# A change to a kernel

A Trainium2 kernel in Tile. Each change is traced through the code before it is run; then its result is given, and at the end why.

## The inputs

From the reference program:

~~~python
kernel_name = 'mk_decoder_postln_d2_seqx_r8_a44d4e'
~~~

The reference program's inputs, by name, type and shape:

~~~text
x: float32 [32, 128, 128]
ctx_1024: float32 [32, 128, 128]
mask_BxS2_bk0: bool [32, 128]
mask_Bx1xSxS2_ik1: int32 [32, 1, 128, 128]
L0_attn_Wk: float32 [128, 128]
L0_attn_Wv: float32 [128, 128]
L0_attn_Wr: float32 [128, 128]
L0_attn_Wo: float32 [128, 128]
L0_attn_spatial_decay: float32 [128]
L0_attn_spatial_first: float32 [128]
L0_attn_mix_k: float32 [128]
L0_attn_mix_v: float32 [128]
L0_attn_mix_r: float32 [128]
L0_xattn_sa_wq: float32 [128, 1024]
L0_xattn_sa_wk: float32 [128, 1024]
L0_xattn_sa_wv: float32 [128, 1024]
L0_xattn_sa_wo: float32 [1024, 128]
L0_xattn_sa_bo: float32 [128]
L0_xattn_ca_wq: float32 [128, 1024]
L0_xattn_ca_wk: float32 [128, 1024]
L0_xattn_ca_wv: float32 [128, 1024]
L0_xattn_ca_wo: float32 [1024, 128]
L0_xattn_ca_bo: float32 [128]
L0_xattn_ln1_g: float32 [128]
L0_xattn_ln1_b: float32 [128]
L0_xattn_ln2_g: float32 [128]
L0_xattn_ln2_b: float32 [128]
L0_xattn_ln3_g: float32 [128]
L0_xattn_ln3_b: float32 [128]
L0_xattn_fc1_w: float32 [128, 512]
L0_xattn_fc1_b: float32 [512]
L0_xattn_fc2_w: float32 [512, 128]
L0_xattn_fc2_b: float32 [128]
L0_ffn_norm_weight: float32 [128]
L0_ffn_gate_w: float32 [8, 128]
L0_ffn_w1: float32 [8, 256, 128]
L0_ffn_b1: float32 [8, 256]
L0_ffn_w2: float32 [8, 128, 256]
L0_ffn_b2: float32 [8, 128]
L1_attn_Wq: float32 [128, 128]
L1_attn_bq: float32 [128]
L1_attn_Wk: float32 [128, 128]
L1_attn_bk: float32 [128]
L1_attn_Wv: float32 [128, 128]
L1_attn_bv: float32 [128]
L1_attn_Wo: float32 [128, 128]
L1_attn_bo: float32 [128]
L1_xattn_Wq: float32 [128, 128]
L1_xattn_bq: float32 [128]
L1_xattn_Wk: float32 [128, 128]
L1_xattn_bk: float32 [128]
L1_xattn_Wv: float32 [128, 128]
L1_xattn_bv: float32 [128]
L1_xattn_Wo: float32 [128, 128]
L1_ffn_gate_w: float32 [8, 128]
L1_ffn_w1: float32 [8, 128, 448]
L1_ffn_w2: float32 [8, 448, 128]
L1_ffn_w3: float32 [8, 128, 448]
~~~

## The kernel

This version passes the check below. Parts that the changes do not touch are left out, as marked.

~~~python
from contextlib import ExitStack
import numpy as np
import concourse.bass as bass
import concourse.tile as tile
from concourse import mybir
from concourse.masks import make_identity
F32 = mybir.dt.float32
FR = mybir.dt.float32r
BF = mybir.dt.bfloat16
U8 = mybir.dt.uint8
I32 = mybir.dt.int32
AF = mybir.ActivationFunctionType
ALU = mybir.AluOpType
AX = mybir.AxisListType
PSUM = bass.MemoryType.PSUM
NEG = -3.4028234663852886e38
G = 4
GT = G * 128
SHIFT = {1: 0, 2: 0, 3: 4, 4: 0, 5: -24, 6: 8, 7: 0}
CUTS = 2
CAP = 40
W8 = 7
V9 = 5
WV = 24
VT = 15 * 9 + WV
BUFS = dict(big=5, v=8, qk=3, e=6, pt=4, xs=4, cs=5, xb=2, msk=2, res=2, x=4)
TAG = dict(y="x", rres="res", wstage="xs", sx="xs", sc="cs", mask0="msk", v="v", qk="qk", e="e", p="pt",
           o="big", sxb="xb", sres="res", ctx="res", fx="xs", fxb="v", fh="big", fres="res", x1="x", fres2="res", lt="res",
           mt="res", acc="xb", ct8="msk", mh="v", mres="res", parts="qk", stack="big", ob="v", ax="cs", at="pt", ar="pt",
           ap="e", ok="pt", ares="cs", oT="v", xwo="pt", mi="xb", m="msk", cx="xs", cc="v", xt="pt", xr="v", xp="e",
           xres="cs", pre="big", turn="xs", turnw="v", kT="xs", kh="x", kl="cs", hot="xs", d="big", w="e", hh="e", hl="qk",
           w2="pt", eo="big", kres="v", mx0="xs", mx1="cs", s0="msk", s1="xb", x="x")
BANKS = dict(mm=3, S=2, PT=2, PV=1)
BANK = dict(xT="PT", rproj="mm", rout="mm", vproj="mm", q="mm", k="mm", scores="S", pT="PT", pv="PV",
            oproj="mm", fc1="mm", fc2="S", logits="mm", logitsT="PT", cT="PT", hid="mm", outp="S", b2="PT", bank="PV",
            v9="mm", rope="mm", cross0="mm", cross1="S", mrow="PT", norm="PT", oT="S", aout="PT", one="mm", silu0="mm",
            silu1="S", xout="PT", turn="PT", turnw="PT", count="PT", disp0="S", disp1="mm", h1="mm", h3="S", h13="mm", eo="PT",
            eo0="PT", comb="mm")
L5 = dict(load=-2, pre=0, route=0, hid=4, outp=5, turn=5, post=6, done=7)
L6 = dict(pre=0, rope=2, v=3, part=5, spill=12, take=16, smax=19, mrow=19, mread=4, probs=29, values=30,
          norm=32, oproj=34, done=38)
L7 = dict(pre=1, one=2, v=3, part=4, spill=9, mask=13, take=13, probs=14, values=16, oproj=18, ln=22, done=24)
L8 = dict(pre=3, logit=4, route=8, load=7, start=11)
FC = dict(load=-11, pre=-10, fc1=-8, fc2=-7, post=-6, done=-5)
AHEAD = {2: 8, 3: 32, 4: 24, 5: 20, 6: 40, 7: 164}
DRAIN = 3
LAG = dict(pre=1, proj=2, v0=2, v1=6, scores=3, pv=6, oproj=7)
class Later:
    def __init__(self, get):
        self.get = get
    def __getitem__(self, k):
        return self.get()[k]
class Net:
    def __init__(self, ctx, tc, a, ngroups):
        self.ctx, self.tc, self.nc, self.a, self.ng = ctx, tc, tc.nc, a, ngroups
        nc = self.nc
        self.cst = ctx.enter_context(tc.tile_pool(name="cst", bufs=1))
        self.wp = ctx.enter_context(tc.tile_pool(name="wp", bufs=1))
        self.ps = ctx.enter_context(tc.tile_pool(name="ps", bufs=1, space=PSUM))
        self.sm = ctx.enter_context(tc.tile_pool(name="sm", bufs=3))
        self.dp = ctx.enter_context(tc.tile_pool(name="dp", bufs=1, space=bass.MemoryType.DRAM))
        self.hand = {}
        self.toturn, self.topv = [], []
        self.last = self.seen = self.pvz = self.dst = self.spare = self.spare2 = None
        self.wk = ctx.enter_context(tc.tile_pool(name="wk", bufs=1))
        self.ident = self.cst.tile([128, 128], F32, name="ident")
        make_identity(nc, self.ident)
        self.identb = self.cst.tile([128, 128], BF, name="identb")
        nc.gpsimd.tensor_copy(self.identb, self.ident)
        self.mhalf = self.cst.tile([128, G], F32, name="mhalf")
        nc.gpsimd.memset(self.mhalf, -0.5)
        self.rev = self.cst.tile([128, 8], F32, name="rev")
        nc.gpsimd.iota(self.rev, [[-1, 8]], base=8, channel_multiplier=0,
                       allow_small_or_imprecise_dtypes=True)
    def pst(self, use):
        tag = BANK[use]
        return self.ps.tile([128, 512], F32, name=tag, tag=tag, bufs=BANKS[tag])
    def t(self, use, shape=None, dt=F32, p=128):
        tag = TAG[use]
        return self.wk.tile([p] + (shape or [GT]), dt, name=tag, tag=tag, bufs=BUFS[tag])
    def tok(self, tag):
        return self.t(tag, [G, 128])
    def row(self, key, n=128, pool=None):
        t = (pool or self.cst).tile([128, n], F32, name="row_" + key)
        self.nc.sync.dma_start(out=t, in_=self.a[key].partition_broadcast(128))
        return t
    def col(self, key, n=1, pool=None):
        t = (pool or self.cst).tile([128, n], F32, name="col_" + key)
        self.nc.sync.dma_start(out=t, in_=self.a[key])
        return t
    def w8(self, dt=F32):
        return self.wp.tile([128, 2064], dt, name="w8", tag="w8", bufs=W8)
    def load(self, dst, key, lo=0):
        n = dst.shape[-1]
        self.nc.sync.dma_start(out=dst, in_=self.a[key][:, lo:lo + n])
        return dst
    def halves(self, st, hi, lo):
        self.nc.scalar.copy(hi, st)
        self.nc.gpsimd.tensor_tensor(lo, st, hi.bitcast(F32), ALU.subtract)
    def split_slab(self, key, lo=0, n=1024, t=None):
        if t is None:
            t = self.w8(FR)
        hi, lw = t[:, 0:n], t[:, n:2 * n]
        for c in range(0, n, 512):
            m = min(512, n - c)
            st = self.wp.tile([128, 512], F32, name="wst", tag="wst", bufs=1)[:, :m]
            self.nc.sync.dma_start(out=st, in_=self.a[key][:, lo + c:lo + c + m])
            self.halves(st, hi[:, c:c + m], lw[:, c:c + m])
        return hi, lw
    def split(self, src, tag):
        nc = self.nc
        hi, lo = self.t(tag, dt=FR), self.t(tag, dt=FR)
        nc.scalar.copy(hi, src)
        nc.vector.tensor_tensor(lo, src, hi.bitcast(F32), ALU.subtract)
        return hi, lo
    def mm3(self, out, wh, wl, xh, xl):
        mm = self.nc.tensor.matmul
        mm(out=out, lhsT=wh, rhs=xh, start=True, stop=False)
        mm(out=out, lhsT=wh, rhs=xl, start=False, stop=False)
        mm(out=out, lhsT=wl, rhs=xh, start=False, stop=True)
    def block(self, calls, *waits):
        tc = self.tc
        def mm(out, lhsT, rhs, more):
            if more is None:
                return self.nc.tensor.transpose(out, lhsT, rhs)
            return self.nc.tensor.matmul(out=out, lhsT=lhsT, rhs=rhs, **more)
        dep = lambda i, of, kind: tc.add_manual_dep(
            i, of.name, mybir.DependencyInfo(kind, mybir.DependencyReason.DATA), reason="block")
        for n, (out, w, x, more) in enumerate(calls):
            if n == 0:
                i = mm(out, w, x, more)
                for z in waits:
                    dep(i.ins, z.ins, mybir.DependencyClass.Sync)
            else:
                with tc.high_priority():
                    i = mm(out, w, x, more)
            if self.last is not None:
                dep(i.ins, self.last.ins, mybir.DependencyClass.NoSync)
            self.last = i
    def joint(self, first=(), *waits, hold=True):
        turn = self.toturn.pop(0) if self.toturn and len(self.toturn) >= (2 if hold else 1) else None
# ... lines 142 to 147 left out
        if val:
            waits.append(val[0])
            values = val[1]()
        self.block(first + turns + values, *waits)
        if turn:
            turn[2]()
        if val:
            val[2]()
    def half_turns(self, pts, es):
        calls = []
        for h in range(2):
            for b in range(G):
                for z in range(2):
                    r = slice(z * 64, z * 64 + 64)
                    calls.append((pts[z][:, (h * G + b) * 64:(h * G + b) * 64 + 64], es[h][r, b * 128:(b + 1) * 128],
                                  self.ident[r, r], None))
        return calls
    def getx(self, g):
        x = self.tok("x")
        self.nc.sync.dma_start(out=x, in_=self.src[g])
        return x
    def putx(self, g, x, final=False, queue=None):
        if final:
            d = self.a["out"][g * G:(g + 1) * G].rearrange("b s d -> s b d")
        else:
            self.stage[g] += 1
            d = self.src[g] = self.dp.tile([128, G, 128], F32, name=f"x{self.stage[g]}_{g}")
        (queue or self.nc.sync).dma_start(out=d, in_=x)
    def xT_ps(self, x):
        t = self.pst("xT")
        for b in range(G):
            self.nc.tensor.transpose(t[:, b * 128:(b + 1) * 128], x[:, b, :], self.ident)
        return t
    def ln(self, r, eps, gb=None, act=False):
        nc = self.nc
        R = range(r.shape[1])
        st = self.sm.tile([128, G, 6], F32, name="bst")
        mv = self.sm.tile([128, G, 2], F32, name="bmv")[:, 0:len(R)]
# ... lines 186 to 190 left out
        if act:
            nm = self.sm.tile([128, G], F32, name="bnm")
            nc.gpsimd.tensor_tensor(nm, mv[:, :, 0], rs, ALU.mult)
            nc.gpsimd.tensor_scalar(nm, nm, -1.0, 0.0, ALU.mult, ALU.add)
        def apply(x=None):
            if x is None:
                x = self.tok("y")
            for b in R:
                if act:
                    nc.scalar.activation(x[:, b, :], r[:, b, :], AF.Identity, bias=nm[:, b:b + 1], scale=rs[:, b:b + 1])
                elif gb is None:
                    nc.vector.tensor_scalar(x[:, b, :], r[:, b, :], mv[:, b, 0:1], rs[:, b:b + 1],
# ... lines 203 to 208 left out
    def rsq(self, v, eps):
        nc = self.nc
        n = v.shape[1]
        t = self.sm.tile([128, G], F32, name="rsqv")[:, 0:n]
        nc.gpsimd.tensor_scalar(t, v, float(eps), 1.0, ALU.add, ALU.mult)
        rs = self.sm.tile([128, G], F32, name="rsq")[:, 0:n]
        nc.gpsimd.tensor_tensor(rs, t, self.mhalf[:, 0:n], ALU.pow)
        return rs
    def rwkv_setup(self):
# ... lines 218 to 224 left out
        self.rone = self.cst.tile([128, 3], F32, name="rone")
        nc.vector.tensor_scalar(self.rone, v[:, 0:3], -1.0, 1.0, ALU.mult, ALU.add)
        self.ru = self.cst.tile([128, 1], F32, name="ru")
        nc.vector.tensor_scalar(self.ru, v[:, 4:5], 1.0 / 128, None, ALU.mult)
        ew = self.cst.tile([128, 1], F32, name="ew")
        nc.scalar.activation(ew, v[:, 3:4], AF.Exp, scale=1.0 / 128)
        self.ewt = t[:, 0:516].rearrange("p (b s) -> p b s", b=G)
        nc.vector.memset(self.ewt, 0.0)
        nc.vector.tensor_scalar(self.ewt[:, :, 1:129], self.ewt[:, :, 1:129], ew, None, ALU.add)
    def rwkv_parts(self, g, done, cuts=1):
        nc, a = self.nc, self.a
        st = {}
# ... lines 237 to 239 left out
        C = [slice(c * n, c * n + n) for c in range(cuts)]
        fl = lambda t: t.rearrange("p b s -> p (b s)")
        def some(*names):
            t = self.w8()
            for i, m in enumerate(names):
                st[m] = r3(t[:, i * 516:i * 516 + (516 if m in ("zb", "za", "sb", "sa") else GT)])
        def load(c):
            src = a["xT"].rearrange("d (b s) -> d b s", s=128)[:, g * G:(g + 1) * G, :]
            if c.start == 0:
                some("xT", "xx", "er", "v")
            xT, xx = st["xT"][:, c], st["xx"][:, c]
            nc.gpsimd.memset(xx[0:32, :, 0:1], 0.0)
            nc.gpsimd.memset(xx[32:64, :, 127:128], 0.0)
            nc.sync.dma_start(out=xT, in_=src[:, c])
            nc.sync.dma_start(out=xx[64:128], in_=src[64:128, c])
            nc.sync.dma_start(out=xx[0:32, :, 1:128], in_=src[0:32, c, 0:127])
            nc.sync.dma_start(out=xx[32:64, :, 0:127], in_=src[32:64, c, 1:128])
        def mix(c):
            if c.start == 0:
                some("m0", "m1", "m2", "eku")
            xT, xx = st["xT"][:, c], st["xx"][:, c]
            eng.tensor_tensor(xx, xx, xT, ALU.subtract)
            for i in range(3):
                nc.vector.scalar_tensor_tensor(st[f"m{i}"][:, c], xx, self.rone[:, i:i + 1], xT, ALU.mult, ALU.add)
        def proj(c):
# ... lines 265 to 269 left out
            for i in range(3):
# ... lines 271 to 273 left out
                if i == 0:
                    nc.scalar.activation(zb[:, :, 1:129], p, AF.Exp)
                    nc.scalar.activation(st["eku"][:, c], p, AF.Exp, bias=self.ru)
                elif i == 1:
                    nc.scalar.copy(st["v"][:, c], p)
                else:
                    nc.scalar.activation(st["er"][:, c], p, AF.Exp, scale=-1.0)
        def scan(c):
            nc.vector.tensor_tensor(st["za"][:, c, 1:129], st["zb"][:, c, 1:129], st["v"][:, c], ALU.mult)
            for z in "ba":
                nc.vector.tensor_tensor_scan(fl(st["s" + z][:, c]), fl(self.ewt[:, c]), fl(st["z" + z][:, c]), 0.0,
                                             ALU.mult, ALU.add)
        def ratio(c):
            if c.start == 0:
                st["x"] = self.getx(g)
            v, eku = st["v"][:, c], st["eku"][:, c]
            eng.tensor_tensor(v, eku, v, ALU.mult)
            eng.tensor_tensor(v, v, st["sa"][:, c, 0:128], ALU.add)
            eng.tensor_tensor(eku, eku, st["sb"][:, c, 0:128], ALU.add)
            nc.vector.scalar_tensor_tensor(eku, st["er"][:, c], 1.0, eku, ALU.add, ALU.mult)
            nc.vector.reciprocal(eku, eku)
            eng.tensor_tensor(v, v, eku, ALU.mult)
        def out(c):
            if c.start == 0:
                st["r"] = self.tok("rres")
            o = self.pst("rout").rearrange("p (b d) -> p b d", d=128)
            for b in range(G)[c]:
                nc.tensor.matmul(out=o[:, b, :], lhsT=st["v"][:, b, :], rhs=self.rw[:, 384:512], start=True, stop=True)
            r = st["r"][:, c]
            nc.vector.tensor_tensor(r, o[:, c], st["x"][:, c], ALU.add)
            st["ln", c.start] = self.ln(r, 1e-5)
        def post(c):
            if c.start == 0:
                st["y"] = self.tok("y")
            st["ln", c.start](st["y"][:, c])
            if c.stop == G:
                done(st["y"])
                self.x1[g] = self.src[g]
                if cuts > 1:
                    self.hand[g] = st["y"]
# ... lines 314 to 336 left out
    def xattn_units(self, g, getw, kv, done):
        nc = self.nc
        w = Later(getw)
        st = {}
        def load():
            st["x"] = self.hand.pop(g) if g in self.hand else self.getx(g)
            if kv:
                st["c"] = self.ctx_load(g)
            st["mu"] = self.sm.tile([128, GT], U8, name="mu8", bufs=1)
            nc.sync.dma_start(out=st["mu"], in_=self.a["mask0"][g * GT:(g + 1) * GT].partition_broadcast(128))
        def pre():
            st["xh"], st["xl"] = self.split(self.xT_ps(st.pop("x")), "sx")
            st["kh"], st["kl"] = self.split(st.pop("c"), "sc") if kv else (st["xh"], st["xl"])
            msk = self.t("mask0")
            nc.gpsimd.tensor_scalar(msk, st.pop("mu"), NEG, 0.0, ALU.mult, ALU.add)
            st["msk"] = msk
            st["v"] = {}
        def vproj(half, b):
            f = slice(half * 512, half * 512 + 512)
            t = slice(b * 128, (b + 1) * 128)
            vp = self.pst("vproj")
            self.mm3(vp, st["kh"][:, t], st["kl"][:, t], w["wv"][0][:, f], w["wv"][1][:, f])
            v = self.t("v")
            (nc.scalar.copy if b % 2 else nc.vector.tensor_copy)(v, vp)
            st["v"][half, b] = v
        def proj(p):
            f = slice(p * 128, (p + 1) * 128)
            qp = self.pst("q")
            self.mm3(qp, w["wq"][0][:, f], w["wq"][1][:, f], st["xh"], st["xl"])
            qk = self.t("qk", [2, GT])
            qt, kt = qk[:, 0, :], qk[:, 1, :]
            nc.scalar.copy(qt, qp)
            kp = self.pst("k")
            self.mm3(kp, w["wk"][0][:, f], w["wk"][1][:, f], st["kh"], st["kl"])
            nc.vector.tensor_copy(kt, kp)
            st["q", p] = qt, kt
        def scores(p):
# ... lines 374 to 384 left out
            for h in range(2):
                e = self.t("e")
                mx = self.sm.tile([128, G], F32, name="mx")
                nm = self.sm.tile([128, G], F32, name="nm")
                su = self.sm.tile([128, G], F32, name="su")
                ri = self.sm.tile([128, G], F32, name="ri")
# ... lines 391 to 395 left out
                for b in range(G):
                    t = slice(b * 128, (b + 1) * 128)
                    nc.scalar.activation(e[:, t], e[:, t], AF.Exp, bias=nm[:, b:b + 1], scale=0.125,
                                         accum_out=su[:, b:b + 1])
                nc.vector.reciprocal(ri, su)
# ... lines 401 to 404 left out
            def turns():
                pts.extend(self.pst("pT") for _ in range(2))
                return self.half_turns(pts, es)
            def copies():
                ts = [self.t("p") for _ in range(2)]
                for h in range(2):
                    for z in range(2):
                        d = ts[h].rearrange("p (b z i) -> p b z i", z=2, i=64)[:, :, z, :]
                        s_ = pts[z][:, h * 256:h * 256 + 256].rearrange("p (b i) -> p b i", i=64)
                        last = (nc.vector.tensor_copy if h else nc.scalar.copy)(d, s_)
                self.topv.append((last, lambda: pv(p, lambda h, b: ts[h][:, b * 128:b * 128 + 128]), lambda: keep(p)))
            self.toturn.append((i, turns, copies))
        def pv(p, pt):
            o = st["o", p] = self.pst("pv")
            calls = []
            for b in range(G):
                t = slice(b * 128, (b + 1) * 128)
                for h in range(2):
                    c = (p % 4) * 128 + h * 64
                    calls.append((o[h * 64:h * 64 + 64, t], st["v"][p // 4, b][:, c:c + 64], pt(h, b),
                                  dict(start=True, stop=True)))
            return calls
        def keep(p):
            o = st.pop(("o", p))
            if p % 4 == 0:
                st["ot", p // 4] = self.t("o", [4, GT])
            ot = st["ot", p // 4][:, p % 4, :]
            if p % 2 == 0:
                nc.scalar.copy(ot, o)
            else:
                nc.vector.tensor_copy(ot, o)
            if p == 7:
                st["all"] = True
        def again():
            st["x"] = self.getx(g)
        def bias():
            x = st.pop("x")
            st["xb"] = self.tok("sxb")
            nc.gpsimd.tensor_tensor(st["xb"], x, w["bo"].unsqueeze(1).to_broadcast([128, G, 128]), ALU.add)
        def oproj():
            o = self.pst("oproj").rearrange("p (b d) -> p b d", d=128)
            for b in range(G):
                for p in range(8):
                    nc.tensor.matmul(out=o[:, b, :], lhsT=st["ot", p // 4][:, p % 4, b * 128:(b + 1) * 128],
                                     rhs=w["wo"][:, p * 128:(p + 1) * 128], start=p == 0, stop=p == 7)
            res = self.tok("sres")
            nc.vector.tensor_tensor(res, o, st["xb"], ALU.add)
            st["ln"] = self.ln(res, 1e-5, w["gb"])
        units = []
        for p in range(8):
            u = [(LAG["proj"], lambda p=p: proj(p)), (LAG["scores"], lambda p=p: scores(p))]
            if kv and g == self.ng - 1 and p > 7 - DRAIN:
                u.append((LAG["scores"] + DRAIN, lambda: self.joint(hold=False)))
            if p == 0:
# ... lines 459 to 469 left out
    def ctx_load(self, g):
        t = self.t("ctx")
        self.nc.sync.dma_start(out=t, in_=self.a["ctxT"][:, g * GT:(g + 1) * GT])
        return t
    def fc_w(self):
        w = {"gb": (self.row("ln3_g"), self.row("ln3_b"))}
        self.wx = self.w8(FR)
        w["f1"] = self.split_slab("fc1_w", 0, 512, self.wx)
        w["f2"] = self.load(self.w8()[:, 0:512] if self.spare2 is None else self.spare2, "fc2_w")
        w["b1"] = self.col("fc1_b", 4)
        w["b2"] = self.row("fc2_b")
        return w
# ... lines 482 to 484 left out
        st = {}
        def load():
            st["x"] = self.getx(g)
        def pre():
            x = st["x"]
            st["xh"], st["xl"] = self.split(self.xT_ps(x), "fx")
            xb = self.tok("fxb")
            nc.gpsimd.tensor_tensor(xb, x, w["b2"].unsqueeze(1).to_broadcast([128, G, 128]), ALU.add)
            st["xb"] = xb
        def fc1(f):
            c = slice(f * 128, (f + 1) * 128)
            hp = self.pst("fc1")
            self.mm3(hp, w["f1"][0][:, c], w["f1"][1][:, c], st["xh"], st["xl"])
            if f == 0:
                st["h"] = self.t("fh", [4, GT])
            nc.scalar.activation(st["h"][:, f, :], hp, AF.Gelu, bias=w["b1"][:, f:f + 1])
        def fc2():
            o = self.pst("fc2").rearrange("p (b d) -> p b d", d=128)
            for b in range(G):
                for f in range(4):
                    nc.tensor.matmul(out=o[:, b, :], lhsT=st["h"][:, f, b * 128:(b + 1) * 128],
                                     rhs=w["f2"][:, f * 128:(f + 1) * 128], start=f == 0, stop=f == 3)
            res = self.tok("fres")
            nc.vector.tensor_tensor(res, o, st["xb"], ALU.add)
            st["ln"] = self.ln(res, 1e-5, w["gb"])
            st["x1"] = self.tok("x1")
            nc.sync.dma_start(out=st["x1"], in_=self.x1[g])
        def post():
            res = self.tok("fres2")
            nc.vector.tensor_tensor(res, st["ln"](), st["x1"], ALU.add)
            st["ln"] = self.ln(res, 1e-5)
        return [load, pre] + [lambda f=f: (fc1(f), fc1(f + 1)) for f in (0, 2)] + [fc2, post,
                                                                                         lambda: done(st["ln"]())]
    def top2(self, v):
# ... lines 519 to 523 left out
        for i in range(2):
            m = sm.tile([128, 2 * G], F32, name=f"t_m{i}")[:, 0:n]
            nc.vector.reduce_max(m, v, AX.X)
            eq = sm.tile([128, 2 * G, 8], F32, name="t_eq", bufs=2)[:, 0:n]
            nc.vector.tensor_tensor(eq, v, m.unsqueeze(2).to_broadcast(e8), ALU.is_equal)
            nc.vector.tensor_tensor(eq, eq, rev, ALU.mult)
            c = sm.tile([128, 2 * G], F32, name="t_c")[:, 0:n]
            nc.vector.reduce_max(c, eq, AX.X)
            o = sm.tile([128, 2 * G, 8], F32, name=f"t_oh{i}", bufs=2)[:, 0:n]
# ... lines 533 to 535 left out
            if i == 0:
                v2 = sm.tile([128, 2 * G, 8], F32, name="t_v2", bufs=1)[:, 0:n]
# ... lines 538 to 540 left out
    def logits(self, gw, xh, xl, lg):
        nc = self.nc
        lp = self.pst("logits")
        self.mm3(lp[0:8, :], gw[0], gw[1], xh, xl)
        lt = self.t("lt", p=8)
        nc.scalar.copy(lt, lp[0:8, :])
        tp = self.pst("logitsT")
        for b in range(G):
            nc.tensor.transpose(tp[:, b * 8:b * 8 + 8], lt[:, b * 128:(b + 1) * 128], self.ident[0:8, 0:8])
        nc.vector.tensor_copy(lg, tp[:, 0:G * 8].rearrange("p (b e) -> p b e", e=8))
    def gate_w(self, key):
        nc = self.nc
        t = self.col(key, 8)
        hi = self.cst.tile([128, 8], FR, name=key + "h")
        lo = self.cst.tile([128, 8], FR, name=key + "l")
        nc.vector.tensor_copy(hi, t)
        nc.vector.tensor_tensor(lo, t, hi.bitcast(F32), ALU.subtract)
        return hi, lo
    def moe_w(self):
        w = {}
        w["w1"] = [self.split_slab("moe_w1", i * 1024) for i in range(2)]
        w["w2"] = None
        w["b1"] = self.col("moe_b1", 16)
        w["nw"] = self.col("moe_nw", 1)
        w["g"] = self.gate_w("moe_gate")
        w["b2"] = self.cst.tile([8, 128], F32, name="moe_b2")
        self.nc.sync.dma_start(out=w["b2"], in_=self.a["moe_b2"])
        return w
    def moe_units(self, g, getw, done):
        nc, sm = self.nc, self.sm
        w = Later(getw)
        st = {}
        def load():
            st["x"] = self.getx(g)
        def pre():
            x = st.pop("x")
            ss = sm.tile([128, G], F32, name="ss")
# ... lines 578 to 580 left out
            v = sm.tile([128, G], F32, name="rsqv")
            nc.gpsimd.tensor_scalar(v, ss, 1.0 / 128, 1e-6, ALU.mult, ALU.add)
            rs = sm.tile([128, G], F32, name="rsq")
# ... lines 584 to 588 left out
            tl = self.t("mx1" if g % 2 else "mx0", dt=FR)
            nc.scalar.activation(th, tp, AF.Copy, scale=w["nw"])
            nc.vector.scalar_tensor_tensor(tl, tp, w["nw"], th.bitcast(F32), ALU.mult, ALU.subtract)
            st["t"] = th, tl
# ... lines 593 to 595 left out
        def route():
            lg = sm.tile([128, G, 8], F32, name="lg")
            self.logits(w["g"], *st["t"], lg)
            (o1, o2), (m1, m2) = self.top2(lg)
            d = sm.tile([128, G], F32, name="d")
            nc.vector.tensor_tensor(d, m1, m2, ALU.subtract)
            th = sm.tile([128, G], F32, name="th")
            nc.scalar.activation(th, d, AF.Tanh, scale=0.5)
            p = sm.tile([128, 2, G], F32, name="p")
            nc.vector.tensor_scalar(p[:, 0, :], th, 0.5, 0.5, ALU.mult, ALU.add)
            nc.vector.tensor_scalar(p[:, 1, :], th, -0.5, 0.5, ALU.mult, ALU.add)
            c = sm.tile([128, G, 8], F32, name="c")
# ... lines 608 to 611 left out
        def turn_c():
            c = st["c"]
            tp = self.pst("cT")
            for b in range(G):
                nc.tensor.transpose(tp[0:8, b * 128:(b + 1) * 128], c[:, b, :], self.ident)
            ct = self.t("ct8", p=8)
            nc.scalar.copy(ct, tp[0:8, :])
            st["ct"] = ct
        def hid(e):
            hs = []
            for i in range(2):
                k = e * 2 + i
                hi, lo = w["w1"][k // 8]
                f = slice(k % 8 * 128, k % 8 * 128 + 128)
                hp = self.pst("hid")
                self.mm3(hp, hi[:, f], lo[:, f], *st["t"])
                h = self.t("mh")
                nc.scalar.activation(h, hp, AF.Gelu, bias=w["b1"][:, k:k + 1])
                hs.append(h)
            st["h", e] = hs
        def outp(e):
            hs = st.pop(("h", e))
            o = self.pst("outp").rearrange("p (b d) -> p b d", d=128)
            acc, c = st["acc"], st["c"]
            for b in range(G):
                for i in range(2):
                    k = e * 2 + i
                    nc.tensor.matmul(out=o[:, b, :], lhsT=hs[i][:, b * 128:(b + 1) * 128],
                                     rhs=w["w2"][:, k * 128:k * 128 + 128], start=i == 0, stop=i == 1)
            for b in range(G):
                nc.vector.scalar_tensor_tensor(acc[:, b, :], o[:, b, :], c[:, b, e:e + 1], acc[:, b, :],
                                               ALU.mult, ALU.add)
        def post():
            o = self.pst("b2").rearrange("p (b d) -> p b d", d=128)
            for b in range(G):
                nc.tensor.matmul(out=o[:, b, :], lhsT=st["ct"][:, b * 128:(b + 1) * 128], rhs=w["b2"],
                                 start=True, stop=True)
            res = self.tok("mres")
            nc.vector.tensor_tensor(res, o, st["acc"], ALU.add)
            st["ln"] = self.ln(res, 1e-5)
# ... lines 652 to 660 left out
    def parts3(self, q, p, r, rev=False):
        nc = self.nc
        i, j, k = p[::-1] if rev else p
        nc.gpsimd.tensor_scalar(i, q, 1.0, 0.0, ALU.mult, ALU.add)
        nc.gpsimd.tensor_tensor(r, q, i, ALU.subtract)
        nc.gpsimd.tensor_scalar(j, r, 1.0, 0.0, ALU.mult, ALU.add)
        nc.gpsimd.tensor_tensor(k, r, j, ALU.subtract)
    def scratch(self, k):
        if self.dst is None:
            self.dst = []
            for i in range(3):
                d = self.dp.tile([64, 2, 8, 2, GT], BF, name=f"d_st{i}")
                self.nc.sync.dma_start(out=d[48:64], in_=self.a["pad_bf"])
                self.dst.append(d)
        return self.dst[k % 3]
    def parts(self):
        return self.t("parts", [3, 2, GT], BF)
    def spill(self, k, p):
        dma = self.nc.sync.dma_start
        d = self.scratch(k)
        rows = lambda lo, n: d[lo * 8:(lo + n) * 8].rearrange("(a d) r q z t -> (d r q) a z t", d=8)
        dma(out=rows(0, 3), in_=p)
        for z in range(2):
            dma(out=rows(3, 2)[:, :, z, :], in_=p[:, z:z + 2, z, :])
        dma(out=rows(5, 1)[:, 0], in_=p.rearrange("p a z t -> p (a z) t")[:, 0:6:5, :])
        return d
    def stack(self, d, h, slab=False):
        if slab:
            s = self.wp.tile([128, 4128], BF, name="w8", tag="w8", bufs=W8)
            s = s[:, 0:8 * GT].rearrange("p (q z t) -> p q z t", q=8, z=2)
        else:
            s = self.t("stack", [8, 2, GT // 2], BF)
        for par in range(2):
            self.nc.sync.dma_start(out=s[par * 64:par * 64 + 64], in_=d[:, par, :, :, h * 256:h * 256 + 256])
        return s
    def pad9(self):
        self.v9 = []
        t = self.w8()
        self.more9(t[:, 768:2064])
        return t[:, 0:768]
    def more9(self, t):
        for k in range(min(t.shape[1] // VT, V9 * G - len(self.v9))):
            c = t[:, k * VT:k * VT + VT]
            v = c[:, 0:144].rearrange("p (h c) -> p h c", c=9)
            self.nc.gpsimd.memset(v[:, :, 8:9], 1.0)
            self.nc.gpsimd.memset(c[:, 144:VT], 0.0)
            self.v9.append((v, c))
    def values9(self, j, v, ps, ob, last):
        nc = self.nc
        pq = j % 2
        o = self.bank()
        calls = []
        for par in range(2):
            c = (pq * 2 + par) * 128
            for k in range(4):
                h = 2 * (pq * 4 + k) + par
                calls.append((o[k * 32:k * 32 + WV, c:c + 128], v[:, h * 9:h * 9 + WV], ps[par][:, k * 128:(k + 1) * 128],
                              dict(start=True, stop=True, tile_position=(0, k * 32))))
        self.block(calls, last)
        ob = ob or self.t("ob")
        nc.scalar.copy(ob[:, pq * 256:pq * 256 + 256], o[:, pq * 256:pq * 256 + 256])
        return ob
    def bank(self):
        if self.pvz is None:
            self.pvz = self.pst("bank")
            self.nc.vector.memset(self.pvz, 0.0)
        return self.pvz
    def v9proj(self, g, b, kh, kl, wh, wl, bv):
        vp = self.pst("v9")
        t = slice(b * 128, (b + 1) * 128)
        self.mm3(vp[:, 0:128], kh[:, t], kl[:, t], wh, wl)
        k = (g + 1) % V9 * G + b
        if k >= len(self.v9):
            self.more9(self.w8())
        v, c = self.v9[k]
        h8 = lambda t: t.rearrange("p (h d) -> p h d", d=8)
        self.nc.vector.tensor_tensor(v[:, :, 0:8], h8(vp[:, 0:128]), h8(bv), ALU.add)
        return c
    def att_w(self):
        w = {}
        w["w"] = self.split_slab("a1_w", 0, 640)
        self.w9 = c = self.pad9()
        for i, k in enumerate(("wo", "cos", "sin", "bv", "bo")):
            w[k] = c[:, i * 128:(i + 1) * 128]
            src = self.a["a1_" + k]
            self.nc.sync.dma_start(out=w[k], in_=src.partition_broadcast(128) if k[0] == "b" else src)
        w["b"] = self.col("a1_b", 4)
        return w
    def att_units(self, g, getw, done):
        nc, sm = self.nc, self.sm
        w = Later(getw)
        st = {}
        b3 = lambda t: t.rearrange("p (b s) -> p b s", s=128)
        bc = lambda t: t.unsqueeze(1).to_broadcast([128, G, 128])
        def load():
            st["x"] = self.getx(g)
        def pre():
            st["xh"], st["xl"] = self.split(self.xT_ps(st.pop("x")), "ax")
        def rope(i, half):
            n = 2 * i + 1 - half
            f = slice(n * 128, n * 128 + 128)
            qp = self.pst("rope")
            self.mm3(qp, w["w"][0][:, f], w["w"][1][:, f], st["xh"], st["xl"])
            t = self.t("at")
            nc.vector.scalar_tensor_tensor(b3(t), b3(qp), w["b"][:, n:n + 1], bc(w["cos" if half else "sin"]),
                                           ALU.add, ALU.mult)
            if half:
                nc.gpsimd.tensor_tensor(t, t, st.pop(("t", i)), ALU.add)
            st["t", i] = t
        def part(i):
            if i == 0:
                st["p"] = self.parts()
            self.parts3(st.pop(("t", i)), [st["p"][:, a, i, :] for a in range(3)], self.t("ar"), i == 1)
        def spill():
            st["d"] = self.spill(g, st.pop("p"))
        def take(h):
            st["s", h] = self.stack(st["d"], h, g > 1 and h == 0)
        def vproj(b):
            st["v", b] = self.v9proj(g, b, st["xh"], st["xl"], w["w"][0][:, 512:640], w["w"][1][:, 512:640], w["bv"])
        def cross(j, l):
            b, pq = j // 2, j % 2
            t = slice(b % 2 * 128, b % 2 * 128 + 128)
            sk = st["s", b // 2]
            s = [self.pst("cross1" if l else "cross0") for _ in range(2)]
            calls = []
            for k in range(4):
                for par in range(2):
                    p = slice(par * 64, par * 64 + 64)
                    calls.append((s[par][:, k * 128:(k + 1) * 128], sk[p, pq * 4 + k, l, t],
                                  sk[p, pq * 4 + k, 1 - l, t], dict(start=True, stop=True)))
            self.block(calls)
            return s
        def smax(j):
            b, pq = j // 2, j % 2
            s = cross(j, 0)
            if j == 0:
                st["mx"] = sm.tile([128, 2, 2, 8, 2], F32, name="amx", bufs=3)
            for par in range(2):
                nc.vector.reduce_max(st["mx"][:, b // 2, par, pq * 4:pq * 4 + 4, b % 2],
                                     s[par].rearrange("p (k j) -> p k j", j=128), AX.X)
        def mrow(h):
            tp = self.pst("mrow")
            nc.tensor.transpose(tp[0:32, 0:128], st["mx"][:, h].rearrange("p a q b -> p (a q b)"), self.ident)
            p = sm.tile([32, 2, 128], BF, name="m2", bufs=2)
            nc.scalar.activation(p[:, 0, :], tp[0:32, 0:128], AF.Copy, scale=-1.0)
            nc.vector.scalar_tensor_tensor(p[:, 1, :], tp[0:32, 0:128], -1.0, p[:, 0, :], ALU.mult, ALU.subtract)
            st["m", h] = p
        def mwrite(h):
            d = self.dp.tile([2, 32, 128], BF, name="d_m", tag="d_m", bufs=4)
            nc.sync.dma_start(out=d.rearrange("a r i -> r a i"), in_=st.pop(("m", h)))
            st["m", h] = d
        def mread(h):
            d = st.pop(("m", h))
            for par in range(2):
                nc.sync.dma_start(out=st["s", h][par * 64 + 48:par * 64 + 50, :, 0, :],
                                  in_=d[:, par * 16:par * 16 + 16, :].rearrange("a (q b) i -> a q (b i)", b=2))
        def probs(j):
            s = cross(j, 1)
            st["p", j] = []
            for par in range(2):
                p = self.t("ap")
                st["last", j] = nc.scalar.activation(p, s[par], AF.Exp, scale=8 ** -0.5)
                st["p", j].append(p)
        def values(j):
            st["ob", j // 2] = self.values9(j, st["v", j // 2], st.pop(("p", j)), st.get(("ob", j // 2)),
                                              st.pop(("last", j)))
        def norm(b):
            ob = st.pop(("ob", b))
            tp = self.pst("norm")
            for s in range(4):
                nc.tensor.transpose(tp[:, s * 128:(s + 1) * 128], ob[:, s * 128:(s + 1) * 128], self.ident)
            tv = tp.rearrange("p (h c) -> p h c", c=32)
            r = sm.tile([128, 16], F32, name="ar")
            nc.vector.reciprocal(r, tv[:, :, 8])
            if b == 0:
                st["ok"] = self.t("ok", [G, 16, 8])
            nc.vector.tensor_tensor(st["ok"][:, b], tv[:, :, 0:8], r.unsqueeze(2).to_broadcast([128, 16, 8]), ALU.mult)
        def again():
            st["x"] = self.getx(g)
        def bias():
            st["res"] = self.tok("ares")
            nc.gpsimd.tensor_tensor(st["res"], st.pop("x"), bc(w["bo"]), ALU.add)
        def oproj():
            tp = self.pst("oT")
            for b in range(G):
                nc.tensor.transpose(tp[:, b * 128:(b + 1) * 128], st["ok"][:, b].rearrange("p h d -> p (h d)"),
                                    self.ident)
            oT = self.t("oT")
            nc.scalar.copy(oT, tp)
            o = self.pst("aout").rearrange("p (b d) -> p b d", d=128)
            for b in range(G):
                nc.tensor.matmul(out=o[:, b, :], lhsT=oT[:, b * 128:(b + 1) * 128], rhs=w["wo"],
                                 start=True, stop=True)
            res = st.pop("res")
            nc.vector.tensor_tensor(res, o, res, ALU.add)
            st["ln"] = self.ln(res, 1e-5, act=True)
        units = []
        for j in range(8):
            h, odd = j // 4, j % 2
            u = [(L6["smax"], lambda j=j: smax(j)), (L6["probs"], lambda j=j: probs(j), 2),
                 (L6["values"], lambda j=j: values(j), 1)]
            if j == 0:
                u += [(0, load), (L6["pre"], pre), (L6["spill"], spill)]
                u += [(L6["v"] + 2 * b, lambda b=b: vproj(b)) for b in range(G)]
                for i in range(2):
                    u += [(L6["rope"] + 4 * i, lambda i=i: rope(i, 0)), (L6["rope"] + 2 + 4 * i, lambda i=i: rope(i, 1)),
                          (L6["part"] + 4 * i, lambda i=i: part(i))]
            if j % 4 == 0:
                u.append((L6["take"], lambda h=h: take(h)))
            if j % 4 == 3:
                m = L6["mrow"]
                u += [(m, lambda h=h: mrow(h)), (m + 2, lambda h=h: mwrite(h)), (m + L6["mread"], lambda h=h: mread(h))]
            if odd:
                u.append((L6["norm"], lambda b=j // 2: norm(b)))
            if j == 5:
                u += [(L6["norm"] - 2, again), (L6["norm"], bias)]
            if j == 7:
                o = L6["oproj"]
                u += [(o, oproj), (L6["done"], lambda: done(st["ln"](), nc.scalar))]
            units.append([p if len(p) > 2 else (*p, -p[0]) for p in u])
        return units
    def xat_w(self):
        w = {}
        if not hasattr(self, "wx"):
            self.wx = self.w8(FR)
        w["w"] = self.split_slab("x1_w", 0, 384, self.wx[:, 1024:1792])
        w["wo"] = self.load(self.t("xwo"), "x1_wo")
        self.nc.gpsimd.tensor_scalar(w["wo"], w["wo"], 0.5 * 8 ** -0.5, 0.0, ALU.mult, ALU.add)
        w["bv"] = (self.w9 if hasattr(self, "w9") else self.pad9())[:, 640:768]
        self.nc.sync.dma_start(out=w["bv"], in_=self.a["x1_bv"].partition_broadcast(128))
        w["b"] = self.col("x1_b", 2)
        return w
    def xat_units(self, g, getw, done):
        nc = self.nc
        w = Later(getw)
        st = {}
        b3 = lambda t: t.rearrange("p (b s) -> p b s", s=128)
        def load():
            st["x"] = self.getx(g)
            st["c"] = self.ctx_load(g)
        def mload():
            st["mi"] = self.t("mi", [G, 128], I32)
            nc.sync.dma_start(out=st["mi"], in_=self.a["mask1"][:, g * G:(g + 1) * G, :])
        def mask():
            st["m"] = self.t("m", [G, 128], BF)
            nc.vector.tensor_scalar(st["m"], st.pop("mi"), 0.0, -1e9, ALU.is_equal, ALU.mult)
        def pre():
            st["xh"], st["xl"] = self.split(self.xT_ps(st.pop("x")), "cx")
            st["kh"], st["kl"] = self.split(st.pop("c"), "cc")
        def one(i, xh, xl):
            f = slice(i * 128, i * 128 + 128)
            qp = self.pst("one")
            self.mm3(qp, w["w"][0][:, f], w["w"][1][:, f], xh, xl)
            t1 = self.t("xt")
            nc.scalar.activation(t1, qp, AF.Identity, bias=w["b"][:, i:i + 1])
            st["t", i] = t1
        def part(i):
            if i == 0:
                st["p"] = self.parts()
            self.parts3(st.pop(("t", i)), [st["p"][:, a, i, :] for a in range(3)], self.t("xr"), i == 1)
        def spill():
            st["d"] = self.spill(g + self.ng, st.pop("p"))
        def take(h):
            st["s", h] = self.stack(st["d"], h)
        def vproj(b):
            st["v", b] = self.v9proj(g + self.ng, b, st["kh"], st["kl"], w["w"][0][:, 256:384], w["w"][1][:, 256:384],
                                     w["bv"])
        def probs(j):
            b, pq = j // 2, j % 2
            t = slice(b % 2 * 128, b % 2 * 128 + 128)
            s = [self.pst("silu1" if j % 2 else "silu0") for _ in range(2)]
            for par in range(2):
                nc.tensor.matmul(out=s[par], lhsT=self.identb,
                                 rhs=st["m"][:, b, :].unsqueeze(1).to_broadcast([128, 4, 128]), start=True, stop=False)
            calls = []
            for k in range(4):
                for par in range(2):
                    r = slice(par * 64, par * 64 + 64)
                    calls.append((s[par][:, k * 128:(k + 1) * 128], st["s", b // 2][r, pq * 4 + k, 1, t],
                                  st["s", b // 2][r, pq * 4 + k, 0, t], dict(start=False, stop=k == 3)))
            self.block(calls)
            ps = []
            for par in range(2):
                p = self.t("xp")
                nc.scalar.activation(p, s[par], AF.Tanh, scale=0.5 * 8 ** -0.5)
                st["last", j] = nc.vector.scalar_tensor_tensor(p, p, 1.0, s[par], ALU.add, ALU.mult)
                ps.append(p)
            st["p", j] = ps
        def values(j):
            st["ob", j // 2] = self.values9(j, st["v", j // 2], st.pop(("p", j)), st.get(("ob", j // 2)),
                                              st.pop(("last", j)))
        def oproj(b):
            ob = st.pop(("ob", b))
# ... lines 954 to 965 left out
        for j in range(8):
            u = [(L7["probs"], lambda j=j: probs(j), 2), (L7["values"], lambda j=j: values(j), 1)]
            if j == 0:
                u += [(0, load), (L7["pre"], pre), (L7["spill"], spill), (L7["mask"] - 2, mload), (L7["mask"], mask)]
# ... lines 970 to 981 left out
    def cap_w(self):
# ... lines 983 to 985 left out
        w["w2"] = self.dp.tile([4, 128, 2, 1024], F32, name="d_w2")
        w["d13"] = self.dp.tile([7, 128, 2, 1024], F32, name="d_w13")
        w["tri"] = self.cst.tile([128, 128], BF, name="tri")
        nc.sync.dma_start(out=w["tri"], in_=self.a["tri"])
        w["slot"] = self.cst.tile([128, 8, CAP], F32, name="slot")
# ... lines 991 to 994 left out
    def presplit(self, key, i, d):
        nc = self.nc
        t = self.t("pre", [2, 1024], FR)
        for c in range(0, 1024, 512):
            st = self.wp.tile([128, 512], F32, name="wst", tag="wst", bufs=1)
            nc.sync.dma_start(out=st, in_=self.a[key][:, i * 1024 + c:i * 1024 + c + 512])
            self.halves(st, t[:, 0, c:c + 512], t[:, 1, c:c + 512])
        nc.gpsimd.dma_start(out=d[i], in_=t.bitcast(F32))
    def cap_w13(self, w, i):
        t = self.w8(FR)[:, 0:2048].rearrange("p (z c) -> p z c", z=2)
        self.nc.sync.dma_start(out=t.bitcast(F32), in_=w["d13"][i])
        w["w13"].append((t[:, 0, :], t[:, 1, :]))
    def turn(self, c, use):
        nc = self.nc
        tp = self.pst(use)
        for k in range(3):
            n = min(3, 8 - 3 * k) * CAP
            nc.tensor.transpose(tp[0:n, k * 128:k * 128 + 128], c[:, k * 3 * CAP:k * 3 * CAP + n], self.ident)
        t = self.t(use, [384])
        nc.scalar.copy(t[0:3 * CAP, 0:256], tp[0:3 * CAP, 0:256])
        nc.vector.tensor_copy(t[0:2 * CAP, 256:384], tp[0:2 * CAP, 256:384])
        return t
    def cap_sg(self, sg, getw, done):
        nc, sm = self.nc, self.sm
        w = Later(getw)
        st = {}
        NB = 2 * G
        e8 = lambda t: t.unsqueeze(2).to_broadcast([128, NB, 8])
        def load(i):
            st["x", i] = self.getx(2 * sg + i)
        def pre(i):
            x = st.pop(("x", i))
            st["T", i] = self.split(self.xT_ps(x), "kT")
            xf = x.rearrange("p b d -> p (b d)")
            xh = self.t("kh", dt=FR)
            xl = self.t("kl", dt=FR)
            nc.scalar.copy(xh, xf)
            nc.gpsimd.tensor_tensor(xl, xf, xh.bitcast(F32), ALU.subtract)
            st["k", i] = xh, xl
        def logit(i):
            if i == 0:
                st["lg"] = sm.tile([128, NB, 8], F32, name="r_lg", bufs=1)
            self.logits(w["g"], *st.pop(("T", i)), st["lg"][:, i * G:(i + 1) * G, :])
        def route():
            lg = st.pop("lg")
            mx = sm.tile([128, NB], F32, name="r_mx", bufs=1)
            nc.vector.reduce_max(mx, lg, AX.X)
            nc.vector.tensor_tensor(lg, lg, e8(mx), ALU.subtract)
            nc.scalar.activation(lg, lg, AF.Exp)
            s = sm.tile([128, NB], F32, name="r_s", bufs=1)
            nc.vector.reduce_sum(s, lg, AX.X)
# ... lines 1046 to 1048 left out
            m = sm.tile([128, NB, 8], F32, name="r_m", bufs=1)
            mb = sm.tile([128, NB, 8], BF, name="r_mb", bufs=1)
# ... lines 1051 to 1056 left out
            kept = sm.tile([128, NB, 8], F32, name="r_k", bufs=1)
            nc.vector.scalar_tensor_tensor(kept, cnt, float(CAP), m, ALU.is_le, ALU.mult)
            pos = sm.tile([128, NB, 8], F32, name="r_pos", bufs=2)
            nc.vector.tensor_tensor(pos, cnt, kept, ALU.mult)
            pr = sm.tile([128, NB, 8], F32, name="r_pr", bufs=2)
            nc.vector.tensor_tensor(pr, lg, kept, ALU.mult)
            st["pos"], st["pr"] = pos, pr
        def onehot(bb):
            d = self.t("hot", [8, CAP], FR)
            nc.vector.tensor_tensor(d, w["slot"], st["pos"][:, bb, :].unsqueeze(2).to_broadcast([128, 8, CAP]),
                                    ALU.is_equal)
            return d
# ... lines 1069 to 1081 left out
        def weigh(bb):
            c = self.t("w", [8, CAP])
            nc.vector.tensor_tensor(c, onehot(bb).bitcast(F32),
                                    st["pr"][:, bb, :].unsqueeze(2).to_broadcast([128, 8, CAP]), ALU.mult)
            st["ct", bb] = self.turn(c.rearrange("p e c -> p (e c)"), "turnw")
        def w13(k):
            hi, lo = w["w13"][k // 8]
            f = slice(k % 8 * 128, k % 8 * 128 + 128)
            return hi[:, f], lo[:, f]
        N = NB * CAP
# ... lines 1092 to 1113 left out
        def w2load(e):
            st["w2", e] = [self.t("w2", dt=FR) for z in range(2)]
            for z in range(2):
                nc.sync.dma_start(out=st["w2", e][z].bitcast(F32), in_=w["w2"][e // 2, :, z, e % 2 * 512:e % 2 * 512 + 512])
# ... lines 1118 to 1149 left out
        def post(i):
            done(2 * sg + i, st.pop(("ln", i))())
        return dict(load=load, pre=pre, logit=logit, route=route, dispatch=dispatch, weigh=weigh, hid=hid, w2load=w2load,
                    outp=outp, combine=combine, post=post)
    def cap_units(self, nsg, getw, done):
        D = L8["start"]
        P = [dict(self.cap_sg(sg, getw, done), first=sg == 0) for sg in range(nsg)]
# ... lines 1157 to 1173 left out
        def expert(p, e):
            p["w2load"](e)
            p["hid"](e, (0, 1))
            if e:
                p["outp"](e - 1)
            p["hid"](e, (2, 3))
            for b in (((2 * e - 8, 2 * e - 7) if e > 3 else ()) if p["first"] else (e,)):
                p["weigh"](b)
# ... lines 1182 to 1193 left out
def pipeline(items):
    for _, _, f in sorted(items, key=lambda z: (round(z[0], 3), z[1])):
        f()
def build(tc, a, ngroups=8, first=0, last=8):
    with ExitStack() as ctx:
        n = Net(ctx, tc, a, ngroups)
        R = range(ngroups)
        w = {}
        on = lambda k: first <= k < last
        put = lambda k, g: lambda x, queue=None: n.putx(g, x, k == last - 1, queue)
        get = lambda k: lambda: w[k]
        n.stage = [0] * ngroups
# ... lines 1206 to 1210 left out
        def load(k):
            if on(k) and k not in w:
                w[k] = make[k]()
        def place(us, at, step=1):
            for i, u in enumerate(us):
                for lag, f, *rank in u:
                    items.append((at + (i + lag) * step, rank[0] if rank else lag, f))
        def ahead(at, f):
            if at < 0:
                f()
            else:
                items.append((at, 0, f))
        N = 8 * ngroups
# ... lines 1224 to 1244 left out
        if on(3):
            u = first_unit[3]
            FCS = [FC[k] for k in ("load", "pre", "fc1", "fc1", "fc2", "post", "done")]
# ... lines 1248 to 1277 left out
def prep(i):
# ... lines 1279 to 1315 left out
    d["a1_bo"] = c(i["L1_attn_bo"])
    heads = np.array([2 * (pq * 4 + k) + par for pq in range(2) for par in range(2) for k in range(4)])
    rows = (heads[:, None] * 8 + np.arange(8)).reshape(128)
    d["a1_wo"] = c(i["L1_attn_Wo"][rows])
# ... lines 1320 to 1343 left out
def kernel(**inputs):
# ... lines 1345 to 1348 left out
    for name, v in prep({k: np.asarray(v) for k, v in inputs.items()}).items():
        arrays[f"in_{name}_dram"] = v
        a[name] = nc.dram_tensor(f"in_{name}_dram", v.shape, mybir.dt.from_np(v.dtype), kind="ExternalInput").ap()
    a["out"] = nc.dram_tensor("out_0_dram", (32, 128, 128), F32, kind="ExternalOutput").ap()
# ... lines 1353 to 1357 left out
~~~

## The check

Each version is built for the chip and then run in the instruction-level simulator with its race detector on. The run must end, and the outputs must be finite and agree with the reference within bounds. A version can fail by a data race, a semaphore race, a deadlock, NaN or inf, wrong values, a read of memory that it has not written, or a refusal by the build. The simulator fills memory that was never written with NaN and refuses most reads of bytes that still belong to an earlier tile. Tile gives a tile its slot at its first write; tiles of one tag take their slots in the order in which the code first writes them, while other ready work may be reordered; a deadlock over slots is found when the kernel is built.

## Change 1, to the kernel above

~~~diff
--- before.py
+++ after.py
@@ -61,6 +61,7 @@
         self.dp = ctx.enter_context(tc.tile_pool(name="dp", bufs=1, space=bass.MemoryType.DRAM))
         self.hand = {}
         self.toturn, self.topv = [], []
+        self.held = []
         self.last = self.seen = self.pvz = self.dst = self.spare = self.spare2 = None
         self.wk = ctx.enter_context(tc.tile_pool(name="wk", bufs=1))
         self.ident = self.cst.tile([128, 128], F32, name="ident")
@@ -788,11 +789,14 @@
                     p = slice(par * 64, par * 64 + 64)
                     calls.append((s[par][:, k * 128:(k + 1) * 128], sk[p, pq * 4 + k, l, t],
                                   sk[p, pq * 4 + k, 1 - l, t], dict(start=True, stop=True)))
-            self.block(calls)
-            return s
+            return s, calls
         def smax(j):
             b, pq = j // 2, j % 2
-            s = cross(j, 0)
+            before, after = self.held.pop() if self.held else ([], None)
+            s, calls = cross(j, 0)
+            self.block(before + calls)
+            if after:
+                after()
             if j == 0:
                 st["mx"] = sm.tile([128, 2, 2, 8, 2], F32, name="amx", bufs=3)
             for par in range(2):
@@ -815,12 +819,18 @@
                 nc.sync.dma_start(out=st["s", h][par * 64 + 48:par * 64 + 50, :, 0, :],
                                   in_=d[:, par * 16:par * 16 + 16, :].rearrange("a (q b) i -> a q (b i)", b=2))
         def probs(j):
-            s = cross(j, 1)
-            st["p", j] = []
-            for par in range(2):
-                p = self.t("ap")
-                st["last", j] = nc.scalar.activation(p, s[par], AF.Exp, scale=8 ** -0.5)
-                st["p", j].append(p)
+            s, calls = cross(j, 1)
+            def after():
+                st["p", j] = []
+                for par in range(2):
+                    p = self.t("ap")
+                    st["last", j] = nc.scalar.activation(p, s[par], AF.Exp, scale=8 ** -0.5)
+                    st["p", j].append(p)
+            if 8 * g + j + L6["probs"] - L6["smax"] < 8 * self.ng:
+                self.held.append((calls, after))
+            else:
+                self.block(calls)
+                after()
         def values(j):
             st["ob", j // 2] = self.values9(j, st["v", j // 2], st.pop(("p", j)), st.get(("ob", j // 2)),
                                               st.pop(("last", j)))
@@ -857,7 +867,7 @@
         units = []
         for j in range(8):
             h, odd = j // 4, j % 2
-            u = [(L6["smax"], lambda j=j: smax(j)), (L6["probs"], lambda j=j: probs(j), 2),
+            u = [(L6["smax"], lambda j=j: smax(j), 3), (L6["probs"], lambda j=j: probs(j), 2),
                  (L6["values"], lambda j=j: values(j), 1)]
             if j == 0:
                 u += [(0, load), (L6["pre"], pre), (L6["spill"], spill)]
~~~

### Trace

1. The hunks in order.
- `Net.__init__` gains `self.held = []`, a Python list.
- `cross` no longer calls `self.block(calls)`. It returns `s, calls`, with `s` being two PSUM tiles: `cross0` uses tag `mm` (3 banks), `cross1` uses tag `S` (2 banks).
- `smax` pops one held pair, issues `self.block(before + calls)`, runs `after()`, and then does its reduction into `st["mx"]` (tag `amx`, 3 slots).
- `probs` either appends `(calls, after)` to `held` or issues its own block. `after` allocates two `ap` tiles (tag `e`) and sets `st["p", j]` and `st["last", j]`.
- The `smax` unit entry gains an explicit rank 3. No shape or buffer count changes.

2. Pairing of `held` entries. `L6["probs"] - L6["smax"]` is 29 - 19 = 10. With u = 8g + j, `probs` of u runs at base + u + 29 and `smax` of v at base + v + 19, so both meet at v = u + 10.
- First trip, u = 0: `probs` at offset 29, rank 2, and `smax` of v = 10 (g = 1, j = 2) at offset 29, rank 3. The sort key `(round(z[0], 3), z[1])` runs `probs` first, then `smax` pops.
- Middle trip, u = 27: v = 37, the same pairing at offset 56.
- Last trips with ng = 8: u = 53 gives 63 < 64 and is held, then popped by v = 63. u = 54 gives 64 < 64, which is false, so it is issued directly.
- For offsets 19 to 28 the list is empty and `([], None)` is used.
The list never holds more than one entry and ends empty. This assumes the base and step are shared by all of layer 6; `build` is partly left out, so the exact base is not visible.

3. Does `values` read `st["p", j]` before `after` sets it? `values` of u is at offset u + 30, rank 1, one trip after `probs` and the popping `smax` at u + 29. The key exists, and so does `st["last", j]`. Closed by `(L6["values"], lambda j=j: values(j), 1)` with `values=30`. The closures also keep their own j: `after` is defined inside the call `probs(j)`.

4. Could the joined block deadlock over banks? It writes two `S` tiles and then two `mm` tiles. The `S` tiles are drained by the two `nc.scalar.activation(p, s[par], AF.Exp, ...)` calls, which need only the scores; the `mm` tiles are drained by `reduce_max`. Neither drain needs a matmul later in the block. Two tiles against two `S` banks and two against three `mm` banks fit. Tile gives the slot at first write, so allocating the `S` tiles before the `mm` tiles costs nothing. Other users of those tags that could fall between ranks 2 and 3 depend on left-out placement; they would write and drain `S` before the held block writes it, since the held tiles own no slot yet. No cycle is visible.

5. Is PE accumulation harmed by putting both sets in one block? Each call carries `dict(start=True, stop=True)`, so nothing depends on accumulation across calls. The Trainium skill's PSUM page states that the first matmul flag clears bits and not data across a bank, so the four column pieces of one bank survive each other. The `par` operands lie at partitions 0 and 64, each pair writing its own bank, which meets the row-tile warning. That holds in the joined order too, since `s[0]` and `s[1]` are separate tiles.

6. Now the rank change. Which entries share the time of `smax`? Unrated entries become `(*p, -p[0])`. Before the change `smax` had rank -19. For `j % 4 == 3` the list adds `(m, lambda h=h: mrow(h))` with `m = L6["mrow"]` = 19, so `mrow` also has rank -19 and the same time as `smax` of that same unit. The sort is stable, and `smax` stood earlier in `u`, so `smax(3)` ran immediately before `mrow(0)`.
With rank 3 the order at base + 3 + 19 is `mrow(0)` at rank -19 first, and `smax(3)` after it.

7. What does `mrow(0)` need from `smax(3)`? `smax` writes `st["mx"][:, b // 2, par, pq * 4:pq * 4 + 4, b % 2]`.
- j = 0: b = 0, pq = 0, writes h 0, q 0..3, b 0.
- j = 1: q 4..7, b 0.
- j = 2: b = 1, pq = 0, q 0..3, b 1.
- j = 3: q 4..7, b 1, for both par.
`mrow(0)` transposes `st["mx"][:, h].rearrange("p a q b -> p (a q b)")`, all 32 columns. Eight of them (2 par x 4 q at b = 1) have no write in the program yet. The same holds for `mrow(1)`, at the time of `smax(7)`.

8. Might Tile's scheduler restore the order? Dependencies follow the order in which the code records accesses. The `mrow` transpose is recorded before the `reduce_max` of j = 3, so that pair becomes a write after a read, and the reduction is held behind the transpose. No other line writes these columns: `amx` is allocated only at j == 0 and has no memset.

9. What lies in the eight columns for g = 0? `amx` has its own tag in pool `sm`, opened once for the whole kernel, with `bufs=3`. The first tile takes a fresh slot, and the columns hold the simulator's never-written fill. For g = 3, slot reuse would leave bytes of an earlier tile there. From the read, the values go through `tp`, `m2`, `d_m` and `mread` into the stack rows 48 and 49 of each half, and then into every score of `cross(j, 1)` for q 4..7, b 1.

10. Weighing. The `held` pairing, the closures, the `S` banks and the start flags all close. The rank 3 on `smax` places `mrow(0)` of group 0 before the last of the four reductions that it transposes. This is met on every schedule, before any layer 6 probability is formed. The forecast is a failure by a read of never-written columns of `amx` at the first `mrow`, with NaN following if the simulator lets the read go on.

Verdict before the run: it reads memory that it has not written, or goes out of bounds (chance of passing: 3 in 100).

### Result

The version produced NaN or inf.

~~~text
NonfiniteError: PT_17478 has 1024 nan elements, 25%
~~~

## Trying a fix

Steps 6 and 7 found this fault. The tile PT_17478 carries the tag of "mrow"; 8 unwritten columns times 128 give the 1024 NaN elements, 25% of 32 x 128. The repair must put mrow behind the joined smax of its trip, leaving rank 3 for the pairing.

~~~diff
--- before.py
+++ after.py
@@ -880,5 +880,5 @@
             if j % 4 == 3:
                 m = L6["mrow"]
-                u += [(m, lambda h=h: mrow(h)), (m + 2, lambda h=h: mwrite(h)), (m + L6["mread"], lambda h=h: mread(h))]
+                u += [(m, lambda h=h: mrow(h), 4), (m + 2, lambda h=h: mwrite(h)), (m + L6["mread"], lambda h=h: mread(h))]
             if odd:
                 u.append((L6["norm"], lambda b=j // 2: norm(b)))
~~~

At offset 22 the order becomes probs at rank 2, smax(3) at rank 3, mrow(0) at rank 4, so all 32 columns are written before the transpose; mrow(1) follows smax(7) alike. mwrite still comes two trips later and mread four. No tile or bank is added. The risk is a cycle over the PT or S banks with work in left-out places, since mrow now stands later in its trip; the earlier build passed with the joined blocks, which makes that unlikely. Chance of passing: 90 in 100.

The patched version passed the check.

The run confirms that `mrow(h), 4` cures the fault in the simulator; the patched version was not run on a chip. The `held` pairing and `smax` at rank 3 both stay. What it gives up is the early place of `mrow`, now behind all work up to rank 3 of its trip. The forecast's "At offset 22 the order becomes probs at rank 2" is false for group 0: with `probs=29`, its first `probs` comes at offset 29. Its words "the earlier build passed with the joined blocks" hold of the build alone: the only earlier version with joined blocks is change 1, which was built and ran but failed with NaN. The doubt over the `PT` and `S` banks rested on left-out lines, and the build of the patched version found no deadlock there.

## Why change 1 failed

The deciding rule comes from `pipeline`: at one time it sorts by rank, and entries of equal rank keep their list order. A read issued ahead of its only writer gets no wait from Tile, because the pair is recorded as a write after a read.

Before the change the equal ranks, and the place of `smax` first in `u`, protected the transpose.

A chip would also transpose leftover bytes as maxima. A finite leftover cancels in `norm` unless `AF.Exp` overflows or underflows; a NaN or infinite one does not cancel. Not run.

The trace in hindsight. Steps 6 and 7 decided the case and hold: the lost rank tie with `mrow`, and the columns that no reduction had written. Step 9 holds on what those columns contain.

The verdict named the wrong class of failure. It put a read of unwritten memory first, while the simulator let the read go on and the version "produced NaN or inf". Step 10 had this only as its fallback, "with NaN following". The check's text says that such memory is filled with NaN.

The patched version keeps the `held` pairing of steps 2 to 5 and passes, which settles those doubts for the simulator only. Steps 2 and 4 rested on left-out lines of `build`.

To carry over. When a scheduled unit gets an explicit rank, list every unit at the same time that the new rank moves it past, units of equal rank included. Check that each reader of its output still sorts after it and each writer of its inputs before it.
